# A change to a kernel

A Trainium2 kernel in raw Bass. Each change is traced through the code before it is run; then its result is given, and at the end why.

## The inputs

From the reference program:

~~~python
kernel_name = 'mk_hybrid_d2_jaxref_r8_2f08df'
~~~

The reference program's inputs, by name, type and shape:

~~~text
L0_attn_a_hidden_states: float32 [1, 1024, 256]
L0_attn_a_Wq: float32 [256, 256]
L0_attn_a_bq: float32 [256]
L0_attn_a_Wk: float32 [256, 256]
L0_attn_a_bk: float32 [256]
L0_attn_a_Wv: float32 [256, 256]
L0_attn_a_bv: float32 [256]
L0_attn_a_Wo: float32 [256, 256]
L0_attn_a_bo: float32 [256]
L0_attn_a_truth_gate: float32 [1]
L0_attn_a_balance_gate: float32 [1]
L0_attn_a_order_gate: float32 [1]
L0_attn_a_justice_gate: float32 [1]
L0_attn_a_harmony_gate: float32 [1]
L0_attn_b_Wq: float32 [256, 192]
L0_attn_b_Wk: float32 [256, 192]
L0_attn_b_Wv: float32 [256, 384]
L0_attn_b_Wa: float32 [256, 6]
L0_attn_b_Wb: float32 [256, 6]
L0_attn_b_Wg: float32 [256, 384]
L0_attn_b_Wo: float32 [384, 256]
L0_attn_b_conv_wq: float32 [192, 4]
L0_attn_b_conv_wk: float32 [192, 4]
L0_attn_b_conv_wv: float32 [384, 4]
L0_attn_b_A_log: float32 [6]
L0_attn_b_dt_bias: float32 [6]
L0_attn_b_norm_weight: float32 [64]
L0_ffn_W_up: float32 [1024, 256]
L0_ffn_W_gate: float32 [1024, 256]
L0_ffn_W_down: float32 [256, 1024]
L1_attn_a_key: float32 [2, 256, 256]
L1_attn_a_value: float32 [2, 256, 256]
L1_attn_a_Wqkv: float32 [768, 256]
L1_attn_a_Wproj: float32 [256, 256]
L1_attn_a_bproj: float32 [256]
L1_attn_b_Wqd: float32 [256, 64]
L1_attn_b_Wqu: float32 [64, 256]
L1_attn_b_Wqr: float32 [64, 1024]
L1_attn_b_Wkvd: float32 [256, 64]
L1_attn_b_Wku: float32 [64, 256]
L1_attn_b_Wvu: float32 [64, 256]
L1_attn_b_Wkr: float32 [256, 64]
L1_attn_b_Wo: float32 [256, 256]
L1_ffn_gate_w: float32 [8, 256]
L1_ffn_w_up: float32 [704, 256]
L1_ffn_w_gate: float32 [704, 256]
L1_ffn_w_down: float32 [256, 704]
L1_ffn_up_A: float32 [8, 16, 256]
L1_ffn_up_B: float32 [8, 704, 16]
L1_ffn_gate_A: float32 [8, 16, 256]
L1_ffn_gate_B: float32 [8, 704, 16]
L1_ffn_down_A: float32 [8, 16, 704]
L1_ffn_down_B: float32 [8, 256, 16]
~~~

## The kernel

This version passes the check below. Parts that the changes do not touch are left out, as marked.

~~~python
from contextlib import ExitStack
import numpy as np
import concourse.bass as bass
from concourse import mybir
F32 = mybir.dt.float32
BF16 = mybir.dt.bfloat16
U32 = mybir.dt.uint32
ALU = mybir.AluOpType
ACT = mybir.ActivationFunctionType
AX = mybir.AxisListType
P = 128
S = 1024
D = 256
NT = S // P
KT = D // P
HALF = 512
NH2 = S // HALF
HEADS = 16
HD = D // HEADS
# ... lines 20 to 26 left out
        self.ident = self.sb("identity", [P, P], F32)
        self.ones = self.sb("ones_row", [1, P], F32)
        self.ones_sq = self.sb("ones_square", [P, P], F32)
# ... lines 30 to 37 left out
        self.psum = self.ps("psum", [P, 8, HALF], F32)
# ... lines 39 to 43 left out
    def sem(self, name):
        self.n += 1
        self.sems.append(self.nc.alloc_semaphore(f"{name}_{self.n}"))
        return self.sems[-1]
# ... lines 48 to 55 left out
class Norm:
    PAIRS, BEHIND = NT // 2, 3
    def __init__(self, core, tag, scope, room=None):
        self.core, sem = core, lambda n: core.sem(f"{tag}_next_{n}")
# ... lines 60 to 65 left out
        core = self.core
# ... lines 67 to 76 left out
        core, two = self.core, slice(2 * p, 2 * p + 2)
# ... lines 78 to 85 left out
    def act(self, act):
        core = self.core
# ... lines 88 to 91 left out
        for p in range(self.PAIRS):
# ... lines 93 to 96 left out
            act.activation(self.xn[:, 2 * p, :], core.X[:, 2 * p, :], ACT.Identity, bias=core.shift[:, 2 * p:2 * p + 1],
                           scale=core.rstd[:, 2 * p:2 * p + 1]).then_inc(self.xn_even, 1)
# ... lines 99 to 116 left out
def load_inputs(nc, core, x_dram, loads):
    X, ident = core.X, core.ident
    zeroed, made = core.sem("ident_zeroed"), core.sem("consts_made")
# ... lines 120 to 164 left out
def ternary_weights(nc, core, scope, w, loaded):
    scale = core.sb("ternary_scales", [P, 3], F32, scope)
# ... lines 167 to 169 left out
    flat = [ups[:].rearrange("p k n -> p (k n)"), gates[:].rearrange("p k n -> p (k n)"),
# ... lines 171 to 205 left out
def ternary_ffn(nc, core, tag, weights, loads):
    scale, ups, gates, downs = weights
    X, XNT, psum = core.X, core.XNT, core.psum
    sem = lambda n: core.sem(tag + n)
# ... lines 210 to 212 left out
    with ExitStack() as tmp:
# ... lines 214 to 220 left out
        cols = lambda half: slice(half * HALF, (half + 1) * HALF)
        units = [(e, half) for half in range(NH2) for e in range(NE)]
        with nc.Block() as block:
# ... lines 224 to 252 left out
            def _(act):
# ... lines 254 to 259 left out
                for u in range(len(units) + 2):
                    if u < len(units):
# ... lines 262 to 264 left out
                        act.activation(sil[:, u % 2, :], psum[:, 2 * (u % 2), :], ACT.Silu,
                                       scale=scale[:, 0:1]).then_inc(act_done, 1)
# ... lines 267 to 317 left out
def attention_heads(nc, core, tag, causal, V, O, q_max, k_max, keys, queries, shift_row, exp_kw,
                    shift_dt, mask=None, head_loads=None, prep=None, rope=None):
    psum, ident = core.psum, core.ident
    sem = lambda n: core.sem(f"{tag}_{n}")
# ... lines 322 to 588 left out
def attention16(nc, core, tag, early, wv_d, wo_d, biases, gates, pos_d, next_loads):
    X, XNT, psum, ident = core.X, core.XNT, core.psum, core.ident
    sem = lambda n: core.sem(f"{tag}_{n}")
    wq, wk, first_loaded, _ = early
    with ExitStack() as tmp:
# ... lines 594 to 596 left out
        with ExitStack() as tmp2:
# ... lines 598 to 613 left out
            hi, r1, mid, lo = (sem(n) for n in ("high", "rest", "middle", "low"))
# ... lines 615 to 630 left out
            class Prep:
# ... lines 632 to 666 left out
                def act(act):
                    def keep_full(n, half):
# ... lines 669 to 673 left out
                        scale = HD ** -0.5 if gates is None else esc[:]
                        act.activation(full[:, n % 2, half * HALF:(half + 1) * HALF],
                                       psum[:, 2 * (n % 2) + half, :], ACT.Identity,
                                       bias=bqk[:, which, f:f + 1] if gates is not None else 0.0,
                                       scale=1.0 if which else scale).then_inc(full_done, 1)
# ... lines 679 to 684 left out
                    def keep_v(t):
                        act.wait_ge(v_ready, 2 * (t // 2) + 2)
                        act.activation(V[:, t, :, 0:HD], psum[:, 4 + t // 2, (t % 2) * D:(t % 2 + 1) * D].rearrange(
                            "p (h d) -> p h d", d=HD), ACT.Copy,
                            scale=1.0 if gates is None else ebias[:, t:t + 1]).then_inc(v_done, 1)
# ... lines 690 to 723 left out
                def dve(dve):
                    if gates is not None:
                        dve.wait_ge(gates_in, 1)
                        dve.tensor_scalar(ebias[:], pos[:], g3[:, 1:2], 0.05, ALU.mult, ALU.mult).then_inc(factor_in, 1)
                        dve.tensor_scalar(esc[:], g3[:, 0:1], -0.1 / HD ** 0.5, 1.0 / HD ** 0.5,
                                          ALU.mult, ALU.add).then_inc(scale_done, 1)
# ... lines 730 to 736 left out
                def pool(pool):
# ... lines 738 to 740 left out
                    else:
                        pool.wait_ge(factor_done, 1)
                        pool.tensor_copy(V[:, :, :, HD], ebias[:].unsqueeze(2).broadcast_to([P, NT, HEADS])).then_inc(pads, 1)
# ... lines 744 to 750 left out
                    for t in range(NT):
                        pool.tensor_tensor(X[:, t, :], X[:, t, :], bo[:], ALU.add).then_inc(bias_in, 1)
            class Stacks:
                @staticmethod
                def stack(sp, h):
                    f, rows = h // 8, slice((h % 8) * HD, (h % 8 + 1) * HD)
# ... lines 757 to 762 left out
                    first_of = lambda o, u, r, k: sp.dma_start(
                        o[r, h, :], parts[rows, u, 0:k, :]).then_inc(stacked[h % STACK_SEMS], 16)
                    sp.wait_ge(hi, n + 1)
                    copies(QS, f, 0, ROWS_012, 3)
                    sp.wait_ge(hi, n + 2)
# ... lines 768 to 772 left out
                    sp.wait_ge(lo, n + 1)
                    copies(QS, f, 2, ROWS_0, 1)
                    sp.wait_ge(lo, n + 2)
# ... lines 776 to 798 left out
def project_out(nc, core, tag, O, wo, next_loads, tiles=KT, OT=None, xn=None):
    X, psum, ident = core.X, core.psum, core.ident
    turned, kept, ready, added = (core.sem(f"{tag}_{n}") for n in ("o_turned", "o_features", "proj", "added"))
    with ExitStack() as tmp:
        OT = core.sb("attended_features", [P, tiles, S], F32, tmp) if OT is None else OT
        norm = Norm(core, tag, tmp, xn)
        with nc.Block() as block:
# ... lines 806 to 810 left out
            def _(pe):
                for n in range(NH2 * tiles):
# ... lines 813 to 815 left out
                    for i in range(4):
                        t = 4 * half + i
                        last = pe.transpose(psum[:, n % 4, i * P:(i + 1) * P], O[:, t, f * P:(f + 1) * P], ident[:])
# ... lines 819 to 829 left out
            def _(act):
                for n in range(NH2 * tiles):
                    half, f = n // tiles, n % tiles
                    act.wait_ge(turned, n + 1)
                    act.activation(OT[:, f, half * HALF:(half + 1) * HALF], psum[:, n % 4, :],
                                   ACT.Copy).then_inc(kept, 1)
                norm.act(act)
            @block.vector
            def _(dve):
                for t in range(NT):
                    dve.wait_ge(ready, t + 1)
                    dve.tensor_tensor(X[:, t, :], psum[:, 4 + t % 4, 0:D], X[:, t, :], ALU.add).then_inc(added, 1)
                    dve.wait_ge(added, t + 1)
                    norm.dve(dve, t)
GH, GK, GV = 6, 32, 64
QKW, VWD = GH * GK, GH * GV
# ... lines 846 to 852 stand in the diff
GFIRST = (0, GCH[0])
NBT = 3
CB = GH * (S // P) // NBT
MASKED = -30000.0
# ... lines 857 to 871 left out
def gated_delta(nc, core, tag, d, early):
    X, XNT, psum, ident = core.X, core.XNT, core.psum, core.ident
    sem = lambda n: core.sem(f"{tag}_{n}")
    with ExitStack() as tmp:
        sb = lambda n, shape, dt=F32: core.sb(n, shape, dt, tmp)
        SG = sb("silu_gate", [P, NT, VWD])
        KBE = sb("k_beta_eg", [P, NT, GH, GK])
# ... lines 879 to 885 left out
        tri = sb("upper_ones", [P, P])
        QET = sb("qe_features", [P, 2, S])
        wload = sem("wo_loaded")
        with ExitStack() as mid_scope:
# ... lines 890 to 897 stand in the diff
            t_eye, swept = sem("t_set_to_identity"), [sem(f"swept_{n}") for n in range(NG)]
            compact, laid, t_turned = ([sem(f"{name}_{n}") for n in range(NG)] for name in
                                       ("diagonals_compact", "a_blocks_laid", "t_blocks_turned"))
            slot_of = lambda c: (0, c) if c < GCH[0] else (1, c - GCH[0])
            def compact_diagonals(act, pair):
                n, s = slot_of(2 * NT * pair)
                for q in range(4):
# ... lines 905 to 931 stand in the diff
            QN = sbn("q_normed", [P, NT, GH, GK])
            fk = sbn("key_factors", [P, 5, NT, GH])
            beta = sbn("beta", [P, NT, GH])
            GT = sbn("g_sums_rows", [NT * GH, P])
# ... lines 936 to 938 left out
            with ExitStack() as tmp2:
# ... lines 940 to 943 left out
                with ExitStack() as tmp3:
                    sb3 = lambda n, shape, dt=F32: core.sb(n, shape, dt, tmp3)
                    wqkv, wgab, cw, loaded, _ = early
                    Y = PT[:].rearrange("p (f a) n -> p f (a n)", f=NF)
# ... lines 948 to 954 stand in the diff
                        sp.dma_start(dtb[:], d["dt"].rearrange("(a n) -> a n", a=1).broadcast_to([P, GH])
                                     ).then_inc(head_loads, 16)
                        sp.dma_start(alog[:], d["alog"].rearrange("(a n) -> a n", a=1).broadcast_to([P, GH])
                                     ).then_inc(head_loads, 16)
                    with nc.Block() as block:
# ... lines 960 to 965 left out
                        def _(pool):
                            pool.affine_select(out=tri[:], in_=core.ones_sq[:], compare_op=ALU.is_ge, fill=0.0,
                                               base=0, pattern=[[1, P]], channel_multiplier=-1).then_inc(tri_made, 1)
                        @block.tensor
                        def _(pe):
                            pe.wait_ge(loaded, 16 * 5)
                            def project(f):
                                if f >= 2:
                                    pe.wait_ge(conv, TAPS - 1 + (TAPS - 1) * (f - 2))
                                for half in range(NH2):
                                    for k in range(KT):
                                        last = pe.matmul(psum[:, 2 * (f % 2) + half, :],
                                                         wqkv[:, k, f * P:(f + 1) * P],
                                                         XNT[:, k, half * HALF:(half + 1) * HALF],
                                                         start=(k == 0), stop=(k == KT - 1))
                                last.then_inc(proj, 1)
                            def turn(f):
                                pe.wait_ge(silu, f + 1)
                                for half in range(NH2):
# ... lines 985 to 987 left out
                                    for i in range(4):
                                        t = 4 * half + i
                                        last = pe.transpose(psum[:, 4 + n % 2, i * P:(i + 1) * P],
                                                            Y[:, f, t * P:(t + 1) * P], ident[:])
# ... lines 992 to 1009 left out
                        def _(act):
# ... lines 1011 to 1014 left out
                            for f in range(NF + 1):
                                if f < NF:
                                    act.wait_ge(proj, f + 1)
                                    act.activation(Y[:, f, :], psum[:, 2 * (f % 2):2 * (f % 2) + 2, :
                                                                    ].rearrange("p a n -> p (a n)"),
                                                   ACT.Copy, scale=cw[:, f, TAPS - 1:TAPS]).then_inc(tapped, 1)
                                if f >= 1:
                                    act.wait_ge(conv, (TAPS - 1) * f)
                                    act.activation(Y[:, f - 1, :], Y[:, f - 1, :], ACT.Silu).then_inc(silu, 1)
                                    for half in range(NH2):
                                        n = 2 * (f - 1) + half
                                        act.wait_ge(turned, n + 1)
                                        act.activation(YT[:, 4 * half:4 * half + 4, (f - 1) * P:f * P],
                                                       psum[:, 4 + n % 2, :].rearrange("p (t n) -> p t n", t=4),
                                                       ACT.Copy).then_inc(kept, 1)
                                gate(f)
                            for t in range(NF + 1, NT):
                                gate(t)
                        @block.vector
                        def _(dve):
                            def keep_ab(t):
# ... lines 1036 to 1041 stand in the diff
                                for i in range(1, TAPS):
                                    if i > 1:
                                        dve.wait_ge(conv, (TAPS - 1) * f + i - 1)
                                    dve.scalar_tensor_tensor(Y[:, f, i:], src[:, 0:S - i],
                                                             cw[:, f, TAPS - 1 - i:TAPS - i], Y[:, f, i:],
                                                             ALU.mult, ALU.add).then_inc(conv, 1)
# ... lines 1048 to 1051 left out
                with ExitStack() as tmp3:
# ... lines 1053 to 1062 left out
                    with nc.Block() as block:
                        @block.sync
                        def _(sp):
                            sp.wait_ge(gt_kept, 1)
                            sp.dma_start(g_scratch, GT[:]).then_inc(g_stored, 16)
                            sp.wait_ge(g_stored, 16)
                            for h in range(GH):
                                sp.dma_start(EA[:, h * NT:(h + 1) * NT, :],
# ... lines 1071 to 1077 stand in the diff
                        def _(pe):
                            pe.wait_ge(to_pe, 1)
                            gf = g[:].rearrange("p t h -> p (t h)")
                            pe.matmul(psum[:, 0, 0:NT * GH], tri[:], gf, start=True, stop=True).then_inc(from_pe, 1)
                            pe.matmul(psum[:, 1, 0:NT * GH], core.ones_sq[:], gf, start=True, stop=True).then_inc(from_pe, 1)
                            pe.wait_ge(aux, 3)
                            pe.transpose(psum[0:NT * GH, 2, 0:P], G[:].rearrange("p t h -> p (t h)"), ident[:]
                                         ).then_inc(gt_in, 1)
                        @block.scalar
                        def _(act):
                            act.activation(ea[:], alog[:], ACT.Exp).then_inc(from_act, 1)
                            act.activation(eb[:], AB[:, :, GH:], ACT.Exp, scale=-1.0).then_inc(from_act, 1)
                            act.wait_ge(aux, 1)
                            act.activation(e[:], ax[:], ACT.Exp, scale=-1.0).then_inc(from_act, 1)
# ... lines 1092 to 1099 left out
                            act.activation(GT[:], psum[0:NT * GH, 2, 0:P], ACT.Copy).then_inc(gt_kept, 1)
# ... lines 1101 to 1103 left out
                        def _(dve):
# ... lines 1105 to 1109 left out
                            link(dve.tensor_tensor(x[:], AB[:, :, 0:GH], dtb[:].unsqueeze(1).broadcast_to([P, NT, GH]), ALU.add))
# ... lines 1111 to 1113 left out
                            dve.reduce_sum(ss[:].rearrange("p t h -> p (t h)"),
                                           sq[:].rearrange("p t (h c) -> p (t h) c", c=GK), AX.X).then_inc(sq_done, 1)
                            dve.wait_ge(from_act, 3)
                            dve.tensor_scalar(u[:], e[:], 1.0, None, ALU.add).then_inc(aux, 1)
# ... lines 1118 to 1138 left out
                            for h in range(GH):
                                rows = slice(32 * (h % 4), 32 * (h % 4) + 32)
# ... lines 1141 to 1149 left out
            with ExitStack() as tmp2:
# ... lines 1151 to 1165 left out
                with nc.Block() as block:
                    @block.gpsimd
                    def _(pool):
                        pool.memset(AD[1][:, GCH[1]:, :], 0.0)
                        pool.tensor_scalar(mask[:], tri[:], -MASKED, MASKED, ALU.mult, ALU.add).then_inc(masked, 1)
                        for i, (o, src, f, w) in enumerate(((QE, QE, fk[:, 1], GK), (KBE[:], KD, fk[:, 3], GK))):
                            pool.tensor_tensor(o, src, f.unsqueeze(3).broadcast_to([P, NT, GH, w]), ALU.mult).then_inc(scaled, 1)
                        pool.wait_ge(scaled, 2)
                        for o, f, w in ((KD, fk[:, 4], GK), (BV, beta[:], GV)):
                            pool.tensor_tensor(o, o, f.unsqueeze(3).broadcast_to([P, NT, GH, w]), ALU.mult).then_inc(scaled, 1)
                    @block.tensor
                    def _(pe):
# ... lines 1178 to 1189 left out
                        def p_and_a(n):
# ... lines 1191 to 1194 left out
                            for j in range(4):
                                cols = slice((4 * half + j) * P, (4 * half + j + 1) * P)
                                for i, (h, _) in enumerate(pairs[n]):
                                    rows = slice(32 * (h % 4), 32 * (h % 4) + 32)
# ... lines 1199 to 1209 left out
                    def _(act):
                        def keep(n):
# ... lines 1212 to 1214 left out
                            act.activation(o[0:w, f, half * HALF:(half + 1) * HALF], psum[0:w, n % 2, :],
                                           ACT.Copy).then_inc(kept, 1)
                        for n in range(EACH):
                            keep(n)
                        for n, b in enumerate(blocks):
                            act.wait_ge(e_sub, n + 1)
                            act.activation(EA[:, of(b)], EA[:, of(b)], ACT.Exp).then_inc(e_exp, 1)
# ... lines 1222 to 1228 left out
                    def _(dve):
                        dve.wait_ge(masked, 1)
                        for n in range(len(blocks) + 1):
                            if n < len(blocks):
                                h, half = blocks[n]
                                dve.wait_ge(g_spread[h], 16)
                                for j in range(4):
                                    c = NT * h + 4 * half + j
                                    last = dve.scalar_tensor_tensor(EA[:, c], EA[:, c], G[:, 4 * half + j, h:h + 1], mask[:],
                                                                    ALU.subtract, ALU.min)
                                last.then_inc(e_sub, 1)
                            if n >= 1:
# ... lines 1241 to 1244 left out
                                dve.tensor_tensor(four(PT[:, c]), slot(n - 1)[:, :, :, 0], four(EA[:, c]),
                                                  ALU.mult).then_inc(p_done, 1)
                                dve.wait_ge(p_done, n)
                                dve.scalar_tensor_tensor(four(EA[:, c]), slot(n - 1)[:, :, :, 1], -1.0, four(EA[:, c]),
                                                         ALU.mult, ALU.mult).then_inc(a_done, 1)
            norm_scope.close()
            TT = core.sb("t_inverse_transposed", [P, GH * NT, P], F32, mid_scope)
            nWT = core.sb("minus_w_features", [P, 2, S], F32, mid_scope)
            with ExitStack() as tmp2:
# ... lines 1254 to 1264 stand in the diff
                half_bank = lambda b: psum[:, 2 * (b % BANKS):2 * (b % BANKS) + 2, :].rearrange("p a (c n) -> p (a c) n", n=P // 2)[:, 0:CB]
                lo, hi = slice(0, P // 2), slice(P // 2, P)
                BANKS = 3
                UB = CB // 4
                def t_rows(q, c):
                    n, s = slot_of(c)
                    return AD[n][group(q), s, :]
# ... lines 1272 to 1299 stand in the diff
                                                     t_rows(q, c), start=True, stop=True)
                            last.then_inc(x_in, 1)
                        def y32(b):
                            pe.wait_ge(x_kept, 2 * (b + 1))
                            for i, c in enumerate(chunks(b)):
                                pe.matmul(bank(b, 0)[group(1), i], t_columns(1, c), X32[group(1), b, i],
                                          start=True, stop=True)
                            for i, c in enumerate(chunks(b)):
                                for q in (1, 3):
                                    last = pe.matmul(bank(b, 1)[group(q - 1), i], X32[group(q), b, i],
# ... lines 1310 to 1405 stand in the diff
                sb2 = lambda n, shape, dt=F32: core.sb(n, shape, dt, tmp2)
                St = sb2("state", [P, 2, GV])
                SD = EA.rearrange("p c n -> p (c n)")[:, 0:16 * GV].rearrange("p (a f h n) -> p a f h n", a=2, f=2, h=4)
                own = sb2("own_block", [P, 4, GV])
# ... lines 1410 to 1414 left out
                with nc.Block() as block:
# ... lines 1416 to 1421 left out
                    def _(pe):
                        def by_state(o, lhsT, t):
                            for f, (w, nh) in enumerate(WID):
# ... lines 1425 to 1428 left out
                        def u_from_v(t):
                            if t >= 2:
                                pe.wait_ge(u_kept, t - 1)
                            for h in range(GH):
                                pe.matmul(psum[:, t % 2, h * GV:(h + 1) * GV], TT[:, h * NT + t, :], BV[:, t, h, :],
                                          start=(h == 0), stop=False, skip_group_check=True)
                        u_from_v(0)
                        for t in range(NT):
                            pe.wait_ge(blocked, 2 * t + 2)
                            by_state(psum[:, t % 2, 0:VWD], nWT, t).then_inc(u_in, 1)
# ... lines 1439 to 1441 left out
                            for h in range(GH):
                                rows = slice(32 * (h % 4), 32 * (h % 4) + 32)
# ... lines 1444 to 1454 left out
                    def _(dve):
# ... lines 1456 to 1460 left out
                        for t in range(NT):
# ... lines 1462 to 1469 left out
                            for f, (w, nh) in enumerate(WID):
                                dve.scalar_tensor_tensor(St[0:w, f, :], St[0:w, f, :], ETH[0:w, f, t:t + 1],
                                                         psum[0:w, 4 + t % 2, f * GV:(f + 1) * GV],
                                                         ALU.mult, ALU.add).then_inc(s_done, 1)
# ... lines 1474 to 1480 left out
                    def _(act):
                        for t in range(NT):
                            act.wait_ge(o_in, t + 1)
                            act.activation(O[:, t, :], psum[:, 2 + t % 2, 0:VWD], ACT.Copy).then_inc(o_kept, 1)
            with ExitStack() as tmp2:
# ... lines 1486 to 1489 left out
                with nc.Block() as block:
                    @block.gpsimd
                    def _(pool):
                        for t in range(NT):
                            pool.tensor_tensor(SG[:, t].rearrange("p (h c) -> p h c", c=GV),
                                               SG[:, t].rearrange("p (h c) -> p h c", c=GV),
                                               nw[:].unsqueeze(1).broadcast_to([P, GH, GV]), ALU.mult).then_inc(sw, 1)
# ... lines 1497 to 1501 left out
                    def _(dve):
# ... lines 1503 to 1509 left out
                        dve.tensor_scalar(ms[:], ms[:], 1.0 / GV, RMS_EPS, ALU.mult, ALU.add).then_inc(to_act, 1)
# ... lines 1511 to 1522 left out
TOPK = 2
# ... lines 1524 to 1550 left out
def routed_ffn(nc, core, tag, w, router_loaded, loaded, all_loaded, next_loads, out_dram=None):
    X, XNT, psum, ident = core.X, core.XNT, core.psum, core.ident
    sem = lambda n: core.sem(f"{tag}_{n}")
    with ExitStack() as tmp:
        sb = lambda n, shape, dt=F32: core.sb(n, shape, dt, tmp)
        MASK = sb("expert_mask", [P, TOPK, S])
        CB = sb("weight_rows", [P, TOPK, S])
# ... lines 1558 to 1560 left out
        with ExitStack() as tmp2:
# ... lines 1562 to 1578 left out
            NP, BUF = len(pairs), 3
            steps = [(0, 0)] + [s for p in range(1, NP) for s in ((p, 0), (p - 1, 1))] + [(NP - 1, 1)]
# ... lines 1581 to 1793 left out
LAT, RD = 64, 64
# ... lines 1795 to 1808 left out
def latent_attention(nc, core, tag, d, early, next_loads):
    X, XNT, psum, ident = core.X, core.XNT, core.psum, core.ident
    sem = lambda n: core.sem(f"{tag}_{n}")
    SC = float(1.0 / np.sqrt(np.float32(HD + RD)))
    w1, wplain, first_loaded, _ = early
    with ExitStack() as tmp:
# ... lines 1815 to 1817 left out
        with ExitStack() as tmpA:
# ... lines 1819 to 1851 left out
            class Prep:
                @staticmethod
                def plain(pe, u, half):
                    out, _, f = PLAIN[u]
                    rows = slice(0, LAT) if out is qT else slice(LAT, P)
# ... lines 1857 to 1969 left out
            class Rope:
                FIRST, BETWEEN, AT, AHEAD = (0, 1), {3: 2, 9: 3}, 5, 4
                @staticmethod
                def pe(pe, h, bank, ring_in):
                    if h == 0:
                        pe.wait_ge(rot, 4)
                    for half in range(NH2):
                        rows, source = (slice(0, LAT), L) if half == 0 else (slice(LAT, P), L2)
# ... lines 1978 to 1994 left out
                def add(pool, h, half):
# ... lines 1996 to 2076 left out
        core = Core(nc, ctx)
# ... lines 2078 to 2164 left out
~~~

## The check

Each version is built for the chip and then run in the instruction-level simulator with its race detector on. The run must end, and the outputs must be finite and agree with the reference within bounds. A version can fail by a data race, a semaphore race, a deadlock, NaN or inf, wrong values, a read of memory that it has not written, or a refusal by the build. The simulator fills memory that was never written with NaN and refuses most reads of bytes that still belong to an earlier tile.

## Change 1, to the kernel above

~~~diff
--- before.py
+++ after.py
@@ -846,7 +846,8 @@
 FW = 2 * QKW + VWD
 NF = FW // P
 TAPS = 4
-T32 = 32
+T32, T16 = 32, 16
+BLOCK = T32 * T32
 GROUP_HEADS = (4, 2)
 NG = len(GROUP_HEADS)
 GCH = tuple(h * (S // P) for h in GROUP_HEADS)
@@ -890,8 +891,11 @@
             sbm = lambda n, shape, dt=F32: core.sb(n, shape, dt, mid_scope)
             PT = sbm("p_by_key", [P, GH * NT, P])
             EA = core.arena[:, 0:EA_ARENA].rearrange("p (c n) -> p c n", n=P)
-            MA, TB = ([sbm(f"{name}_{n}", [P, T32, T32]) for n in range(NG)] for name in ("minus_a_blocks", "t_blocks"))
-            outer = sbm("outer_products", [P, (T32 // 2) ** 2])
+            flat = {name: [sbm(f"{name}_{n}", [P, BLOCK + T32]) for n in range(NG)] for name in ("minus_a_blocks", "t_blocks")}
+            MA, TB = ([a[:, 0:BLOCK].rearrange("p (i t) -> p i t", t=T32) for a in flat[name]]
+                      for name in ("minus_a_blocks", "t_blocks"))
+            outer = sbm("outer_products", [P, 2 * (T16 // 2) ** 2])
+            low_half, high_half = sbm("rows_below_16", [P, 1]), sbm("rows_from_16", [P, 1])
             AD = [sbm("diagonal_blocks", [P, T32, T32]),
                   core.arena[:, EA_ARENA:EA_ARENA + T32 * T32].rearrange("p (c n) -> p c n", n=T32)]
             group = lambda q: slice(q * T32, (q + 1) * T32)
@@ -905,27 +909,32 @@
                     act.activation(AD[n][group(q), s:s + 2 * NT, :], EA[group(q), 2 * NT * pair:2 * NT * (pair + 1), group(q)],
                                    ACT.Copy).then_inc(compact[n], 1)
             def lay_a_blocks(dve, n):
-                dve.transpose(MA[n][:].rearrange("p j t -> p t j"), AD[n][:].rearrange("p c t -> p t c")).then_inc(laid[n], 1)
+                dve.transpose(MA[n].rearrange("p j t -> p t j"), AD[n][:].rearrange("p c t -> p t c")).then_inc(laid[n], 1)
             def turn_t_blocks(dve, n):
-                dve.transpose(MA[n][:].rearrange("p c t -> p t c"), TB[n][:]).then_inc(t_turned[n], 1)
-                dve.transpose(AD[n][:].rearrange("p c j -> p j c"), TB[n][:].rearrange("p t j -> p j t")
+                dve.transpose(AD[n][:].rearrange("p c j -> p j c"), TB[n].rearrange("p t j -> p j t")
                               ).then_inc(t_turned[n], 1)
-            def substitute(dve, n):
+                dve.transpose(MA[n].rearrange("p c t -> p t c"), TB[n]).then_inc(t_turned[n], 1)
+            def diagonal(a):
+                return a[:].rearrange("p (d r) -> p d r", d=2)[:, :, 0:T16 * T32].rearrange("p d (t j) -> p d t j", j=T32)
+            def substitute(dve, n, steps):
                 step = swept[n]
-                dve.wait_ge(t_eye, 16 * NG)
-                dve.wait_ge(laid[n], 1)
-                for i in range(T32 - 1):
-                    rows, cols = T32 - 1 - i, i + 1
-                    prod = outer[:, 0:rows * cols].rearrange("p (t j) -> p t j", j=cols)
+                a, t = diagonal(flat["minus_a_blocks"][n]), diagonal(flat["t_blocks"][n])
+                if 0 in steps:
+                    dve.wait_ge(t_eye, 16 * NG)
+                    dve.wait_ge(laid[n], 1)
+                for i in steps:
+                    rows, cols = T16 - 1 - i, i + 1
+                    prod = outer[:, 0:2 * rows * cols].rearrange("p (d t j) -> p d t j", d=2, j=cols)
                     if i:
                         dve.wait_ge(step, 2 * i)
-                    dve.tensor_tensor(prod, MA[n][:, i, i + 1:].unsqueeze(2).broadcast_to([P, rows, cols]),
-                                      TB[n][:, i, 0:cols].unsqueeze(1).broadcast_to([P, rows, cols]),
+                    dve.tensor_tensor(prod, a[:, :, i, i + 1:T16].unsqueeze(3).broadcast_to([P, 2, rows, cols]),
+                                      t[:, :, i, 0:cols].unsqueeze(2).broadcast_to([P, 2, rows, cols]),
                                       ALU.mult).then_inc(step, 1)
                     dve.wait_ge(step, 2 * i + 1)
-                    dve.tensor_tensor(TB[n][:, i + 1:, 0:cols], TB[n][:, i + 1:, 0:cols], prod,
+                    dve.tensor_tensor(t[:, :, i + 1:, 0:cols], t[:, :, i + 1:, 0:cols], prod,
                                       ALU.add).then_inc(step, 1)
-                dve.wait_ge(step, 2 * (T32 - 1))
+                if T16 - 2 in steps:
+                    dve.wait_ge(step, 2 * (T16 - 1))
             norm_scope = ExitStack()
             sbn = lambda n, shape, dt=F32: core.sb(n, shape, dt, norm_scope)
             KN, KB = sbn("k_normed", [P, NT, GH, GK]), sbn("k_beta", [P, NT, GH, GK])
@@ -948,7 +957,7 @@
                     proj, tapped, conv = sem("proj"), sem("tap"), sem("conv")
                     silu, turned, kept = sem("silu"), sem("turned"), sem("kept")
                     gate_in, gate_out, ab_out = sem("gate_in"), sem("gate_out"), sem("ab_out")
-                    tri_made = sem("tri")
+                    tri_made, halves_made = sem("tri"), sem("halves_made")
                     def loads(sp):
                         sp.dma_start(nw[:], d["nw"].rearrange("(a n) -> a n", a=1).broadcast_to([P, GV])
                                      ).then_inc(wload, 16)
@@ -1036,6 +1045,10 @@
                                 dve.wait_ge(gate_in, t + 1)
                                 dve.wait_ge(gate_out, t + 1)
                                 dve.tensor_copy(AB[:, t, :], psum[:, 6 + t % 2, VWD:VWD + 2 * GH]).then_inc(ab_out, 1)
+                            dve.tensor_reduce(low_half[:], ident[:].rearrange("p (q a) -> p q a", a=T32)[:, :, 0:T16],
+                                              AX.XY, ALU.add).then_inc(halves_made, 1)
+                            dve.wait_ge(halves_made, 1)
+                            dve.tensor_scalar(high_half[:], low_half[:], -1.0, 1.0, ALU.mult, ALU.add)
                             for f in range(NF):
                                 dve.wait_ge(tapped, f + 1)
                                 src = psum[:, 2 * (f % 2):2 * (f % 2) + 2, :].rearrange("p a n -> p (a n)")
@@ -1071,7 +1084,7 @@
                                              g_scratch.rearrange("(a t h) n -> a h t n", a=1, h=GH)[:, h].broadcast_to([P, NT, P])
                                              ).then_inc(g_spread[h], 16)
                             for n in range(NG):
-                                sp.dma_start(TB[n][:].rearrange("p t j -> p (t j)"),
+                                sp.dma_start(flat["t_blocks"][n][:, 0:BLOCK],
                                              d["eye"].rearrange("(a n) -> a n", a=1).broadcast_to([P, T32 * T32])
                                              ).then_inc(t_eye, 16)
                         @block.tensor
@@ -1254,11 +1267,14 @@
                 sb2 = lambda n, shape, dt=F32: core.sb(n, shape, dt, tmp2)
                 T64 = sb2("t_first_half", [P, GH * NT, P // 2])
                 X32 = sb2("a_times_t", [P, NBT, CB, T32])
-                zeroed = sem("zeroed")
-                placed = sem("t_blocks_placed")
+                zeroed, kept_busy = sem("zeroed"), 4
+                x16_in, x16_kept, y16_in, t32_done = (sem(n) for n in ("x16_in", "x16_kept", "y16_in", "t32_done"))
+                columns_placed = sem("t_columns_placed")
+                rows_placed, joined, y64_kept = ([sem(f"{n}_{b}") for b in range(NBT)] for n in
+                                                 ("t_rows_placed", "other_blocks_joined", "y64_kept"))
                 x_in, x_kept, y_in, w_in, w_kept = (sem(n) for n in ("x_in", "x_kept", "y_in", "w_in", "w_kept"))
-                x64_in, x64_kept, y64_in, y64_kept = (sem(n) for n in ("x64_in", "x64_kept", "y64_in", "y64_kept"))
-                joined = sem("off_blocks_joined")
+                x64_in, x64_kept, y64_in = (sem(n) for n in ("x64_in", "x64_kept", "y64_in"))
+                joined_first = sem("first_blocks_joined")
                 chunks = lambda b: range(b * CB, (b + 1) * CB)
                 blk = lambda b: slice(b * CB, (b + 1) * CB)
                 bank = lambda b, i: psum[:, 2 * (b % BANKS) + i, 0:CB * T32].rearrange("p (c n) -> p c n", n=T32)
@@ -1272,28 +1288,77 @@
                 def t_columns(q, c):
                     n, s = slot_of(c)
                     return MA[n][group(q), s, :]
+                X16 = lambda b: X32[:, b].rearrange("p c n -> p (c n)")
+                sixteen = lambda a: a.rearrange("p (c n) -> p c n", n=T16)
+                def keep_busy(pe, bank_of, n):
+                    ones = core.ones_sq[:].bitcast(BF16)
+                    for _ in range(n):
+                        pe.matmul(psum[:, bank_of, 0:2 * P], ones[:, 0:P], ones, start=True, stop=True)
+                def keep_x16(act, b):
+                    act.wait_ge(x16_in, b + 1)
+                    act.activation(X16(b)[:, 0:CB * T16], psum[:, 2 * b, 0:CB * T16], ACT.Copy).then_inc(x16_kept, 1)
+                def add_y16(dve, b):
+                    n, s = slot_of(b * CB)
+                    y = psum[:, 2 * b + 1, :]
+                    dve.wait_ge(y16_in, b + 1)
+                    for o, half, mine, cols in ((AD[n], high_half, y[:, 0:CB * T16], slice(0, T16)),
+                                                (MA[n], low_half, y[:, CB * T16:], slice(T16, T32))):
+                        dve.scalar_tensor_tensor(o[:, s:s + CB, cols], sixteen(mine), half[:, 0:1], o[:, s:s + CB, cols],
+                                                 ALU.mult, ALU.add).then_inc(t32_done, 1)
+                def place_rows(copy, b, **kw):
+                    n, s = slot_of(b * CB)
+                    for q in (0, 1):
+                        copy(T64[group(q), blk(b), group(q)], AD[n][group(q), s:s + CB, :], **kw).then_inc(rows_placed[b], 1)
+                def place_columns(copy, b, **kw):
+                    n, s = slot_of(b * CB)
+                    for q in range(4):
+                        copy(TT[group(q), blk(b), group(q)], MA[n][group(q), s:s + CB, :], **kw).then_inc(columns_placed, 1)
+                def join_first(copy, b, **kw):
+                    copy(T64[group(1), blk(b), group(0)], bank(b, 0)[group(1)], **kw).then_inc(joined_first, 1)
                 def join(copy, b, **kw):
-                    copy(T64[group(1), blk(b), group(0)], bank(b, 0)[group(1)], **kw).then_inc(joined, 1)
                     for q in (0, 2):
-                        copy(TT[group(q), blk(b), group(q + 1)], bank(b, 1)[group(q)], **kw).then_inc(joined, 1)
+                        copy(TT[group(q), blk(b), group(q + 1)], bank(b, 1)[group(q)], **kw).then_inc(joined[b], 1)
                 with nc.Block() as block:
                     @block.tensor
                     def _(pe):
-                        def w_features(b):
-                            pe.wait_ge(y64_kept, b + 1)
-                            pe.wait_ge(placed, 6 * b + 6)
-                            for u in range(UB * b, UB * (b + 1)):
-                                h, half = u // 2, u % 2
-                                rows = slice(32 * (h % 4), 32 * (h % 4) + 32)
-                                if u >= 2:
-                                    pe.wait_ge(w_kept, u - 1)
-                                for j in range(4):
-                                    t = 4 * half + j
-                                    last = pe.matmul(psum[rows, 6 + u % 2, j * P:(j + 1) * P], KBE[:, t, h, :],
-                                                     TT[:, h * NT + t, :], start=True, stop=True)
-                                last.then_inc(w_in, 1)
+                        def w_features(u):
+                            b = u // UB
+                            if u % UB == 0:
+                                pe.wait_ge(y64_kept[b], 1)
+                                pe.wait_ge(columns_placed, 4 * b + 4)
+                                pe.wait_ge(joined[b], 2)
+                            h, half = u // 2, u % 2
+                            rows = slice(32 * (h % 4), 32 * (h % 4) + 32)
+                            if u >= 2:
+                                pe.wait_ge(w_kept, u - 1)
+                            for j in range(4):
+                                t = 4 * half + j
+                                last = pe.matmul(psum[rows, 6 + u % 2, j * P:(j + 1) * P], KBE[:, t, h, :],
+                                                 TT[:, h * NT + t, :], start=True, stop=True)
+                            last.then_inc(w_in, 1)
+                        def x16(b):
+                            pe.wait_ge(t_turned[slot_of(b * CB)[0]], 1)
+                            for i, c in enumerate(chunks(b)):
+                                for q in range(4):
+                                    last = pe.matmul(psum[group(q), 2 * b, i * T16:(i + 1) * T16], EA[group(q), c, group(q)],
+                                                     t_rows(q, c)[:, 0:T16], start=True, stop=True)
+                            last.then_inc(x16_in, 1)
+                        def y16(b):
+                            pe.wait_ge(t_turned[slot_of(b * CB)[0]], 2)
+                            pe.wait_ge(zeroed, 1)
+                            pe.wait_ge(x16_kept, b + 1)
+                            y = lambda q, i: psum[group(q), 2 * b + 1, i * T16:(i + 1) * T16]
+                            for i, c in enumerate(chunks(b)):
+                                for q in range(4):
+                                    pe.matmul(y(q, i), t_columns(q, c), X16(b)[group(q), i * T16:(i + 1) * T16],
+                                              start=True, stop=True)
+                            for i, c in enumerate(chunks(b)):
+                                for q in range(4):
+                                    last = pe.matmul(y(q, CB + i), X16(b)[group(q), i * T16:i * T16 + T32],
+                                                     t_columns(q, c)[:, T16:], start=True, stop=True)
+                            last.then_inc(y16_in, 1)
                         def x32(b):
-                            pe.wait_ge(t_turned[slot_of(b * CB)[0]], 2)
+                            pe.wait_ge(t32_done, 2 * b + 2)
                             for i, c in enumerate(chunks(b)):
                                 for q in (0, 2):
                                     last = pe.matmul(bank(b, 0)[group(q + 1), i], EA[group(q), c, group(q + 1)],
@@ -1310,96 +1375,121 @@
                                                      t_columns(q, c), start=True, stop=True)
                             last.then_inc(y_in, 1)
                         def x64(b):
-                            pe.wait_ge(zeroed, 4)
-                            pe.wait_ge(placed, 6 * b + 2)
-                            pe.wait_ge(joined, 3 * (b + 1))
+                            pe.wait_ge(zeroed, 5)
+                            pe.wait_ge(rows_placed[b], 2)
+                            pe.wait_ge(joined_first, b + 1)
+                            pe.wait_ge(joined[b], 2)
                             for i, c in enumerate(chunks(b)):
                                 last = pe.matmul(half_bank(b)[hi, i], EA[lo, c, hi], T64[lo, c], start=True, stop=True)
                             last.then_inc(x64_in, 1)
                         def y64(b):
                             pe.wait_ge(x64_kept, b + 1)
-                            pe.wait_ge(placed, 6 * b + 4)
+                            pe.wait_ge(columns_placed, 4 * b + 4)
                             for i, c in enumerate(chunks(b)):
                                 last = pe.matmul(half_bank(b)[lo, i], T64[hi, c], TT[hi, c, hi], start=True, stop=True)
                             last.then_inc(y64_in, 1)
-                        for stage in (x32, y32, x64, y64):
+                        pe.wait_ge(swept[0], T16)
+                        keep_busy(pe, 6, 5 * kept_busy)
+                        for stage in (x16, y16, x32, y32, x64, y64):
                             for b in range(2):
                                 stage(b)
+                        x16(2)
+                        w_features(0)
+                        y16(2)
+                        w_features(1)
                         x32(2)
-                        w_features(0)
+                        w_features(2)
                         y32(2)
-                        w_features(1)
+                        w_features(3)
+                        w_features(4)
                         x64(2)
+                        w_features(5)
+                        w_features(6)
                         y64(2)
-                        w_features(2)
+                        for u in range(7, NBT * UB):
+                            w_features(u)
+                        pe.wait_ge(w_kept, NBT * UB - 2)
+                        keep_busy(pe, 6, 2 * kept_busy)
                     @block.scalar
                     def _(act):
-                        def keep_w(b):
-                            for u in range(UB * b, UB * (b + 1)):
-                                h, half = u // 2, u % 2
-                                rows = slice(32 * (h % 4), 32 * (h % 4) + 32)
-                                act.wait_ge(w_in, u + 1)
-                                act.activation(nWT[rows, h // 4, half * HALF:(half + 1) * HALF],
-                                               psum[rows, 6 + u % 2, :], ACT.Copy, scale=-1.0).then_inc(w_kept, 1)
+                        def keep_w(u):
+                            h, half = u // 2, u % 2
+                            rows = slice(32 * (h % 4), 32 * (h % 4) + 32)
+                            act.wait_ge(w_in, u + 1)
+                            act.activation(nWT[rows, h // 4, half * HALF:(half + 1) * HALF],
+                                           psum[rows, 6 + u % 2, :], ACT.Copy, scale=-1.0).then_inc(w_kept, 1)
                         def keep_x32(b):
                             act.wait_ge(x_in, b + 1)
                             for q in (1, 3):
                                 act.activation(X32[group(q), b], bank(b, 0)[group(q)], ACT.Copy).then_inc(x_kept, 1)
-                        def place_t(b, qs):
-                            n, s = slot_of(b * CB)
-                            act.wait_ge(t_turned[n], 2)
-                            for q in qs:
-                                act.activation(T64[group(q), blk(b), group(q)], AD[n][group(q), s:s + CB, :],
-                                               ACT.Copy).then_inc(placed, 1)
-                        def place_t_columns(b, qs):
-                            n, s = slot_of(b * CB)
-                            for q in qs:
-                                act.activation(TT[group(q), blk(b), group(q)], MA[n][group(q), s:s + CB, :],
-                                               ACT.Copy).then_inc(placed, 1)
                         def keep_x64(b):
                             act.wait_ge(x64_in, b + 1)
                             act.activation(T64[hi, blk(b)], half_bank(b)[hi], ACT.Copy).then_inc(x64_kept, 1)
+                        copy = dict(func=ACT.Copy)
+                        act.activation(X32[:].rearrange("p b c n -> p b (c n)")[:, :, CB * T16:(CB + 1) * T16],
+                                       core.ones_sq[:, 0:T16].unsqueeze(1).broadcast_to([P, NBT, T16]),
+                                       ACT.Copy, scale=0.0).then_inc(zeroed, 1)
                         compact_diagonals(act, 2)
-                        for o in (TT[hi, :, lo], TT[group(1), :, group(0)], TT[group(3), :, group(2)],
-                                  T64[group(0), :, group(1)]):
+                        for o in (T64[group(0), :, group(1)], TT[group(1), :, group(0)], TT[group(3), :, group(2)],
+                                  TT[hi, :, lo]):
                             rows, _, n = o.shape
                             act.activation(o, core.ones_sq[P - rows:, 0:n].unsqueeze(1).broadcast_to([rows, GH * NT, n]),
                                            ACT.Copy, scale=0.0).then_inc(zeroed, 1)
-                        keep_x32(0)
-                        place_t(0, (0, 1))
-                        keep_x32(1)
-                        place_t_columns(0, (2, 3, 0, 1))
-                        act.wait_ge(y_in, 1)
-                        join(act.activation, 0, func=ACT.Copy)
-                        place_t(1, (0, 1))
-                        act.wait_ge(y_in, 2)
-                        join(act.activation, 1, func=ACT.Copy)
-                        keep_x64(0)
-                        place_t_columns(1, (2, 3, 0, 1))
-                        keep_x64(1)
                         for b in range(2):
-                            act.wait_ge(y64_in, b + 1)
-                            act.activation(TT[lo, blk(b), hi], half_bank(b)[lo], ACT.Copy).then_inc(y64_kept, 1)
+                            keep_x16(act, b)
+                        for b in range(2):
+                            act.wait_ge(t32_done, 2 * b + 2)
+                            place_rows(act.activation, b, **copy)
+                            keep_x32(b)
+                        for b in range(2):
+                            act.wait_ge(y_in, b + 1)
+                            join_first(act.activation, b, **copy)
+                            if b == 0:
+                                join(act.activation, b, **copy)
+                        for b in range(2):
+                            keep_x64(b)
+                        keep_x16(act, 2)
+                        act.wait_ge(y64_in, 1)
+                        act.activation(TT[lo, blk(0), hi], half_bank(0)[lo], ACT.Copy).then_inc(y64_kept[0], 1)
+                        keep_w(0)
+                        keep_w(1)
                         keep_x32(2)
-                        place_t(2, (0, 1))
-                        keep_w(0)
-                        place_t_columns(2, (2, 3, 0, 1))
-                        keep_w(1)
+                        keep_w(2)
+                        act.wait_ge(y_in, 3)
+                        join_first(act.activation, 2, **copy)
+                        for u in (3, 4):
+                            keep_w(u)
                         keep_x64(2)
-                        keep_w(2)
+                        for u in range(5, NBT * UB):
+                            keep_w(u)
                     @block.vector
                     def _(dve):
                         lay_a_blocks(dve, 0)
-                        substitute(dve, 0)
+                        substitute(dve, 0, range(T16 - 1))
                         turn_t_blocks(dve, 0)
                         dve.wait_ge(compact[1], 4)
                         lay_a_blocks(dve, 1)
-                        substitute(dve, 1)
+                        substitute(dve, 1, range(0, 5))
+                        add_y16(dve, 0)
+                        substitute(dve, 1, range(5, 9))
+                        add_y16(dve, 1)
+                        substitute(dve, 1, range(9, T16 - 1))
                         turn_t_blocks(dve, 1)
+                        for b in range(2):
+                            place_columns(dve.tensor_copy, b)
+                            if b == 0:
+                                dve.wait_ge(y_in, 2)
+                                join(dve.tensor_copy, 1)
+                        dve.wait_ge(y64_in, 2)
+                        dve.tensor_copy(TT[lo, blk(1), hi], half_bank(1)[lo]).then_inc(y64_kept[1], 1)
+                        add_y16(dve, 2)
+                        dve.wait_ge(t32_done, 6)
+                        place_rows(dve.tensor_copy, 2)
+                        place_columns(dve.tensor_copy, 2)
                         dve.wait_ge(y_in, 3)
                         join(dve.tensor_copy, 2)
                         dve.wait_ge(y64_in, 3)
-                        dve.tensor_copy(TT[lo, blk(2), hi], half_bank(2)[lo]).then_inc(y64_kept, 1)
+                        dve.tensor_copy(TT[lo, blk(2), hi], half_bank(2)[lo]).then_inc(y64_kept[2], 1)
             O = core.sb("delta_out", [P, NT, VWD], F32, mid_scope)
             wo = core.sb("delta_wo", [P, 3, D], F32, mid_scope)
             with ExitStack() as tmp2:
~~~

### Trace

1. Hunks in order.
- Constants: adds `T16` = 16 and `BLOCK` = 1024.
- Scope: MA and TB become views of flat [P, 1056] tensors. `outer` shrinks to 128 columns. `low_half` and `high_half` are new [P, 1] tensors.
- `turn_t_blocks` now writes AD first and MA second. `substitute` covers two 16-wide diagonal blocks and takes a step range.
- Conv block: makes the two masks, with semaphore `halves_made`.
- Eye DMA: the target is `flat["t_blocks"][n][:, 0:BLOCK]`.
- Inverse block setup: new semaphores x16/y16/t32_done, `columns_placed`, and per-b `rows_placed`, `joined`, `y64_kept`, plus `joined_first`.
- Helpers: `keep_busy`, `keep_x16`, `add_y16`, the place and join functions, and the stages x16 and y16 on banks 2b and 2b+1.
- Queues: PE, Activation and Vector orders are rewritten. `w_features` and `keep_w` go per unit, and `keep_busy` runs on bank 6 at both ends.

2. Constants: GH = 6 and S // P = 8 give 48 chunks, so CB = 6·8//3 = 16 and UB = 4. There are NBT·UB = 12 units, u = 0..11. GCH[0] = 32, so b = 0 and 1 sit in slot 0, and b = 2 sits in slot 1.

3. Does `diagonal` stay in bounds and hit the right elements? 1056 splits into two runs of 528. Block 1 starts at 528 = 16·32 + 16, which is row 16, column 16. Its 512 columns end at 1040. Only j < 16 is used, so it stays in the diagonal block. Unwritten columns from 1024 on would need row 31 with j ≥ 16 of block 1, and these are never addressed: `i + 1:T16` and `0:cols` stop at 16. `outer` needs at most 2·8·8 = 128 columns (i = 7), exactly its size.

4. Substitution counts: step i waits 2i, then 2i+1. The last is i = 14, and then the wait is 30 = 2·15. The ranges 0..4, 5..8 and 9..14 keep the numbering. `swept[0]` ≥ 16 on PE is reached after i = 7. All counts close.

5. Masks: `low_half` sums the first 16 columns of each 32-group of the identity row, giving 1 for p % 32 < 16. `halves_made` is waited before `high_half` reads it. The readers are in later blocks.

6. x16 and y16. x16(b) needs AD, and waits for `t_turned` ≥ 1, now the AD transpose. It fills bank 2b columns 0..255. `keep_x16` copies them to X32 columns 0..255. y16's second loop uses `i * T16:i * T16 + T32`, and at i = 15 that is 240..271. Who writes 256..271? The first Activation instruction zeroes `CB * T16:(CB + 1) * T16` for each b, and y16 waits `zeroed` ≥ 1. For i < 15 the extra 16 stationary columns belong to the next chunk and land in output rows 16..31, which `low_half` cancels with finite data. Output columns reach (16+15)·16+16 = 512, exactly one bank.

7. Algebra: x16 gives A·T in the first 16 columns. y16 gives T·A·T, whose rows 16..31 are the missing lower block. `high_half` adds it to AD columns 0..15. The transposed product goes to MA columns 16..31 with `low_half`. This is consistent with rows in AD and transposed rows in MA.

8. Is MA read by the same engine without a wait in `place_columns(0)`? `add_y16(0)` precedes later Vector instructions of `substitute(dve, 1, ...)` whose completions are waited on. The Trainium skill says the Vector queue is strict FIFO. For b = 1, `y_in` ≥ 2 does not come before `place_columns(1)` by accident: the b = 0 trip waits it, and x32(1) waited `t32_done` ≥ 4. For b = 2, `t32_done` ≥ 6 is explicit. Closed.

9. Zero regions and X32 reuse: `zeroed` totals 1 + 4 = 5, and x64 waits 5. `keep_x32(b)` overwrites X32 only after x32(b), which waited `t32_done` ≥ 2b + 2, thus after y16(b). Closed.

10. Deadlock check. x16(2) needs `t_turned[1]`, which Vector gives before its placing. y64(1) needs `columns_placed` ≥ 8, from `place_columns(1)`, whose preceding `y_in` ≥ 2 is met. Activation's `keep_x16(2)` follows both `keep_x64`. w_features(0) needs `y64_kept[0]`, written just before `keep_w(0)`. x32(2) needs `t32_done` ≥ 6, from `add_y16(2)` after `y64_in` ≥ 2. y32(2) needs `x_kept` 6, and Activation reaches it after `keep_w(1)`. x64(2) needs `joined_first` 3, which follows `y_in` ≥ 3. w_features(5) needs `w_kept` ≥ 4 and w_features(6) ≥ 5, and both are met by `keep_w(3)` and `keep_w(4)`. y64(2) then needs `keep_x64(2)`. No cycle.

11. First `keep_busy(pe, 6, 20)`: the operand is ones_sq viewed as [P, 256] bf16, halves 0 or 1.0, finite. The output is bank 6 columns 0..255. Within this block nobody reads bank 6 before w_features(0), which follows on PE in order.

12. Last `keep_busy`: `pe.wait_ge(w_kept, NBT * UB - 2)` is a wait for 10, followed by `keep_busy(pe, 6, 2 * kept_busy)`. Which units use bank 6? `6 + u % 2` gives bank 6 for u = 0, 2, ..., 10. `keep_w(u)` raises `w_kept` to u + 1. Value 10 therefore means units 0..9 are kept. Unit 10 is signalled only by 11.

13. Does another wait cover unit 10? The loop's own rule is `pe.wait_ge(w_kept, u - 1)`: u = 11 waits 10, so the new wait adds nothing after w_features(11). A further write to bank 6 would be like u = 12 and would need 11. No other semaphore on PE follows.

14. The clash: `keep_w(10)` waits `w_in` ≥ 11, then reads `psum[rows, 6, :]` with h = 5, rows 32..63, all 512 columns. `keep_busy` writes all 128 partitions, columns 0..255 of bank 6. PE gets there after only the four matmuls of unit 11, while Activation starts the unit 10 copy when unit 10 is done. The Trainium skill says a TensorE write and a ScalarE read in one bank and quadrant must be kept apart by semaphore, and that a collision raises an error. Besides the bank, the same bytes are overwritten, so nWT for head 5 could take stray values.

15. Ranking: the unordered write against `keep_w(10)` is structural on every schedule. No count, bound or cycle fault was found earlier. The wrong values it might cause come only through this race, so the forecast is a data race on PSUM bank 6 at the end of the inverse block.

Verdict before the run: it fails with a data race (chance of passing: 4 in 100).

### Result

The version failed with a data race.

~~~text
PsumBankConflict: PSUM bank conflict (core 0): Activation READ(psum) and the earlier PE WRITE(psum) both use PSUM bank 6, partitions 32-63, and nothing orders them: the earlier instruction is PE instruction #4304 and engine Activation is only synchronized with PE instructions through #4292.
Prior Instruction I-7829 :  PE Matmult out=[dt.float32@psum_set+3072:[[4096, 128], [1, 256]]] in=[dt.bfloat16@ones_square_5_set:[[256, 128], [1, 256]], dt.bfloat16@ones_square_5_set:[[256, 128], [1, 128]]] start_tensor_calc=True stop_tensor_calc=True tile_size=(128, 128) tile_position=(0, 0) 
Current Instruction I-7899 : ACT Activation wait:S[gd_w_in_254]>=11 out=[dt.float32@minus_w_features_233_set+66560:[[2048, 32], [1, 512]]] in=[dt.float32@psum_set+134144:[[4096, 32], [1, 512]], 0, -1, 0] func=ActivationFunctionType.Copy  update:S[gd_w_kept_255]++1
~~~

## Trying a fix

Steps 12 to 14 found it: I-7829 is the closing `keep_busy` on bank 6, and I-7899 is `keep_w(10)` (`w_in` ≥ 11, partitions 32-63). A repair can make PE wait for `w_kept` 11; other printed `w_kept` waits count correctly.

~~~diff
--- before.py
+++ after.py
@@ -1409,5 +1409,5 @@
                         for u in range(7, NBT * UB):
                             w_features(u)
-                        pe.wait_ge(w_kept, NBT * UB - 2)
+                        pe.wait_ge(w_kept, NBT * UB - 1)
                         keep_busy(pe, 6, 2 * kept_busy)
                     @block.scalar
~~~

Count 11 is raised by `keep_w(10)`, the last reader of bank 6, so the closing matmuls now follow every read there. `keep_w(11)` reads bank 7. No deadlock arises: `keep_w(10)` needs only `w_in` 11, signalled earlier on PE. The remaining risk is a hidden fault in the final values or the later blocks; the stopped run had already passed most of this block, so that risk is small. Chance of passing: 93 in 100.

The patched version passed the check.

The run confirms that waiting for 11 orders the closing matmuls after `keep_w(10)`, and it turned up no second fault in the simulator; the patched version was not run on a chip. The patch cures the fault and keeps the filler on bank 6. It gives up only the filler's overlap with `keep_w(10)`. By the printed waits, a bank whose readers PE has already waited on, such as bank 2, would also serve.

## Why change 1 failed

With two alternating banks, a new write needs a wait that covers the last unit that used its bank in a quadrant it writes. Before the change, the loop's wait of u - 1 sufficed because unit 11 was the last writer in the printed loop.

The PSUM page of the Trainium skill decides that a chip is exposed: a TensorE write against a ScalarE read in one bank and quadrant at the same time raises `PSUM_COLLISION` and spoils reads.

The trace in hindsight. The forecast was right, and by the reported cause: steps 12 to 14 decided it. The patched version keeps the flat views, the extra zeroed columns and the semaphore chain, and the simulator reported no fault in them. The first `keep_busy` on bank 6, step 11, also stays there.

To carry over. When a PSUM write, such as a filler matmul, is added after a double-banked loop, check that a wait covers the last unit that used the target bank in a quadrant it writes: with banks alternating by `u % 2`, the loop's own wait of u - 1 at the last unit does not cover the unit before it.
